# A change to a kernel

A Trainium2 kernel in raw Bass. Each change is traced through the code before it is run; then its result is given, and at the end why.

## The inputs

The reference program's inputs, by name, type and shape:

~~~text
x: float32 [64, 128, 128]
ctx_768: float32 [64, 77, 96]
L0_xattn_w_q: float32 [128, 1024]
L0_xattn_w_kv: float32 [96, 2048]
L0_xattn_w_out: float32 [1024, 128]
L0_xattn_b_out: float32 [128]
L0_ffn_router_w: float32 [8, 128]
L0_ffn_w1: float32 [8, 176, 128]
L0_ffn_w2: float32 [8, 128, 176]
L0_ffn_w3: float32 [8, 176, 128]
L0_ffn_sw1: float32 [176, 128]
L0_ffn_sw2: float32 [128, 176]
L0_ffn_sw3: float32 [176, 128]
~~~

## The kernel

This version passes the check below. Parts that the changes do not touch are left out, as marked.

~~~python
import numpy as np
import concourse.bass as bass
from concourse import mybir
from contextlib import ExitStack
NB, NQ, D = 64, 128, 128
NK, DC = 77, 96
H, DH = 16, 64
E, I = 8, 176
GB = 4
HK = H * NK
KR = 96
IC = I - 128
CG = 64
# ... lines 14 to 20 stand in the diff
TINY = 2.0 ** -60
BIG = 3.0e38
SX = 4096.0
CB = 8
# ... lines 25 to 39 left out
ROUTED = [g // 2 for g in PGRAN]
NR = sum(ROUTED)
NS = NB // GB
# ... lines 43 to 54 stand in the diff
                        mybir.dt.uint32, mybir.dt.int32)
    ACT, ALU, AX = mybir.ActivationFunctionType, mybir.AluOpType, mybir.AxisListType
    ds = bass.ds
    stack = ExitStack()
    with stack:
        def sb(name, shape, dt=F):
            return stack.enter_context(nc.sbuf_tensor(name, shape, dt))
        def bank(name):
            return stack.enter_context(nc.psum_tensor(name, [128, 512], F))
# ... lines 64 to 66 left out
        ys_d = [nc.dram_tensor(f"ys{p}", (PGRAN[p] * GRAN, D), F).ap() for p in range(NP)]
        xp_d = nc.dram_tensor("xp", (NB * NQ, 2 * D), HF).ap()
        X = sb("X", [128, NB, D])
        ctx_raw_t = sb("ctx_raw", [128, NB * NK])
        wv_hi = sb("wv_hi", [DC, H * DH], R)
        wv_lo = sb("wv_lo", [DC, H * DH], R)
        wo_hi = sb("wo_hi", [128, 8, D], HF)
        wo_lo = sb("wo_lo", [128, 8, D], HF)
        cg_hi = sb("cg_hi", [DC, GB * NK], R)
        cg_lo = sb("cg_lo", [DC, GB * NK], R)
        cv_hi = sb("cv_hi", [DC, 2, NK], R)
        cv_lo = sb("cv_lo", [DC, 2, NK], R)
# ... lines 79 to 83 left out
        v_hi = sb("v_hi", [KR, 2, H, DH + 1], HF)
        v_lo = sb("v_lo", [KR, 2, H, DH + 1], HF)
        O = sb("O", [128, 2, H * DH])
        O_hi = sb("O_hi", [128, H * DH], HF)
        O_lo = sb("O_lo", [128, H * DH], HF)
# ... lines 89 to 99 left out
        ident = sb("ident", [128, 128])
        hc = sb("hc", [128, 3, 128], HF)
        kc = sb("kc", [128, NKC])
        rw = sb("rw", [128, E])
# ... lines 104 to 113 stand in the diff
        lgc = sb("lgc", [128, 2, CB, E])
        pk = sb("pk", [128, 2, CB, E])
        rest = sb("rest", [128, CB, E])
# ... lines 117 to 122 left out
        prod = sb("prod", [128, 2, CB, E])
        pos = sb("pos", [128, NCH, 2 * CB], U)
        best = sb("best", [128, NCH, 2 * CB])
        posf = sb("posf", [128, NCH, 2 * CB])
        pos_y = sb("pos_y", [128, NCH, 2 * CB], U)
# ... lines 128 to 130 left out
        with ExitStack() as phase_a:
            def early(name, shape, dt=F):
                return phase_a.enter_context(nc.sbuf_tensor(name, shape, dt))
            a_hi = early("a_hi", [128, H * D], R)
            a_lo = early("a_lo", [128, H * D], R)
            G = early("G", [128, 2 * GB, H, NK])
# ... lines 137 to 147 left out
        siluC = sb("siluC", [128, 2, NT])
        HR = 3
        hA = sb("hA", [128, HR, NT])
# ... lines 151 to 156 stand in the diff
        wq_raw = O[0:DH, :, :].rearrange("p a n -> p (a n)")
        P_flat = P[:, :, :].rearrange("p a n -> p (a n)")
        wv_raw = P_flat[0:DC, 0:H * DH]
        X_flat = X[:, :, :].rearrange("p b n -> p (b n)")
        wk_raw = X_flat[0:DH, XP[2] * D:XP[2] * D + H * DC]
        w2_early = X_flat[:, XP[2] * D:XP[2] * D + 2 * WE]
        W13 = (E + 1) * (128 + CG)
        wo_raw = X_flat[:, XP[3] * D:XP[3] * D + H * DH]
        w1_raw = X_flat[:, XP[3] * D + H * DH:XP[3] * D + H * DH + W13]
        w3_raw = X_flat[:, XP[3] * D + H * DH + W13:XP[3] * D + H * DH + 2 * W13]
        G_flat = G[:, :, :, :].rearrange("p b h k -> p (b h k)")
        hid_h, tri_h, one_h = (hc[:, i, :] for i in range(3))
        SB = [bank(f"S{p}") for p in range(3)]
        QB = [bank(f"Q{p}") for p in range(2)]
# ... lines 171 to 177 stand in the diff
                 "a_G a_Vhi a_exp a_PThi a_Ohi a_xT a_cg a_cv a_x2h p_cv "
                 "d_max d_sub d_Vlo d_rec d_On d_PTlo d_res d_bn d_aggr d_cg d_tab d_step d_gate d_posy "
                 "p_ve p_rstd p_xb p_xln p_x2f p_x2lo p_lg p_M p_pos p_step p_Olo "
# ... lines 181 to 183 left out
        names += [f"sc{r}" for r in range(RING)] + [f"xp{r}" for r in range(4)] + [f"ga{r}" for r in range(YR)]
        s = {n: sem(n) for n in names}
        FIRST, LAST = -GB, NB + 1
# ... lines 187 to 192 left out
        def on(t, lo, hi):
            return lo <= t < hi
        def wait(eng, name, value):
            if value > 0:
                eng.wait_ge(s[name], value)
        def q_bank(j, c):
            return (5 * j + (0, 1, 3, 4)[c]) % 2
        def g_bank(t, k):
            if t < 0 and k == 3:
                return SB[(t - FIRST) % 3]
            return WB[(2, 0, 1, 0)[k]]
# ... lines 204 to 216 left out
        def scattered(eng, b):
            wait(eng, f"sc{b % RING}", 32 * (b // RING + 1))
# ... lines 219 to 232 left out
        def y_bank(m):
            return QB[1] if m > Y_TWO and m % 2 else WB[2]
# ... lines 235 to 247 left out
        for q in range(NS):
            ready = first_of(batch_part(q * GB) + 1) + LAG + 2
            free = max(free, ready) + PACE
# ... lines 251 to 255 left out
        def _(sp):
            for k, (lo, hi) in enumerate(((0, 4), (4, H))):
                sp.dma_start(wk_raw[:, lo * DC:hi * DC], wk_d[:, lo * DC:hi * DC]).then_inc(s[f"ld_qk{k}"], 16)
                sp.dma_start(wq_raw[:, lo * D:hi * D], wq_d[:, lo * D:hi * D]).then_inc(s[f"ld_qk{k}"], 16)
            for k, (lo, hi) in enumerate(CP):
# ... lines 261 to 271 stand in the diff
            sp.dma_start(w1_raw, w1_d).then_inc(s["ld_w1"], 16)
            sp.dma_start(w3_raw, w3_d).then_inc(s["ld_w3"], 16)
            sp.dma_start(kc[:, :], kc_d).then_inc(s["ld_kc"], 16)
            sp.dma_start(hc[:, :, :], hc_d).then_inc(s["ld_hc"], 16)
            def turn_heads(t):
                wait(sp, "s_out", t - 1)
                for name, half_, to, of in (("turn_hi", "a_Ohi", OT_hi, O_hi), ("turn_lo", "p_Olo", OT_lo, O_lo)):
                    sp.wait_ge(s[half_], 2 * t)
                    sp.dma_start(to[:, :, :], of[:, :], transpose=True).then_inc(s[name], 16)
# ... lines 281 to 286 left out
            def clear_edges(t):
                for p in range(NP):
                    i = t - TAB_SLOT[p] - TAB_PIECES + 2
                    if not on(i, 0, EDGE_SLOTS):
# ... lines 291 to 330 left out
            def store_out(i):
                k = ORDER[i]
                wait(sp, "e_X", i + 1)
# ... lines 334 to 345 stand in the diff
                if on(t, 1, NB + 1):
                    turn_heads(t)
                if on(t - 4, 0, NB):
# ... lines 349 to 355 left out
            for n in range(NI + LAG + 2):
                if on(n - LAG - 1, 0, NR):
# ... lines 358 to 362 left out
                if on(LAST + n - 8, LAST - 3, NB):
                    store_rows(LAST + n - 8)
            for i in OUT_ORDER:
                store_out(i)
            sp.wait_ge(s["st_out"], 16 * NS)
# ... lines 368 to 382 stand in the diff
                ins.then_inc(s["p_step"], 1)
                steps.append(1)
                pool.wait_ge(s["p_step"], len(steps))
# ... lines 386 to 390 left out
            def place(c, t):
# ... lines 392 to 394 left out
                step(pool.tensor_tensor(posx[:, :, :], now[:, T_RK:T_ALL].rearrange("p (b e) -> p b e", e=E),
                                        at.unsqueeze(1).broadcast_to([128, CB, E]), ALU.add))
                pool.tensor_tensor(base[:, c + 1, :], now[:, T_ALL:T_END], at, ALU.add).then_inc(s["p_base"], 1)
            def place_picks(c):
                for k in range(2):
                    step(pool.tensor_tensor(prod[:, k, :, :], pk[:, k, :, :], posx[:, :, :], ALU.mult))
                flat = prod[:, :, :, :].rearrange("p k b e -> p (k b) e")
# ... lines 402 to 406 left out
            def index(of, b, k):
                col = k * CB + b % CB
                return bass.IndirectOffsetOnAxis(ap=of[:, b // CB, col:col + 1], axis=0)
            def scatter(b, k):
                pool.indirect_dma_start(out=xs_d[batch_part(b)][:, :], out_offset=index(pos, b, k), in_=x2cat[:, b % RING, :],
                                        in_offset=None).then_inc(s[f"sc{b % RING}"], 16)
# ... lines 413 to 418 left out
            def x2_rows(t):
# ... lines 420 to 426 left out
                pool.tensor_scalar(x2f[:, b % 2, :], X[:, b, :], mv[:, k, 1, 0:1], rstd[:, k, 1:2],
                                   ALU.subtract, ALU.mult).then_inc(s["p_x2f"], 1)
            def x2_low(t):
                b = t - 4
                pool.wait_ge(s["a_x2h"], b + 1)
                pool.tensor_tensor(x2cat[:, b % RING, D:2 * D], x2f[:, b % 2, :], x2cat[:, b % RING, 0:D],
                                   ALU.subtract).then_inc(s["p_x2lo"], 1)
            def spread(t):
                lo, hi = 0 if t + 2 < NB else 1, 2 if t >= 3 else 1
                wait(pool, "d_aggr", t + 3)
                pool.tensor_scalar(ve[:, lo:hi], mv[:, t % 2, lo:hi, 1], EPS, 1.0 / (SX * SX), ALU.add, ALU.mult).then_inc(s["p_ve"], 1)
# ... lines 438 to 445 left out
            def x_loaded(eng, b):
                eng.wait_ge(s[f"ld_x{max(k for k in range(4) if XP[k] <= b)}"], 16)
            def O_low(t):
                for k in range(2):
# ... lines 450 to 452 left out
                    pool.tensor_tensor(O_lo[:, half_], O[:, (t + 1) % 2, half_], O_hi[:, half_], ALU.subtract).then_inc(s["p_Olo"], 1)
            def slot(t):
                if chunk_of(t, S_PLACE) is not None:
                    members(chunk_of(t, S_PLACE))
                if on(t, -1, NB - 1):
# ... lines 458 to 461 left out
                    pool.tensor_scalar(xln[:, (t + 1) % 2, :], X[:, t + 1, :], mv[:, k, 0, 0:1], rstd[:, k, 0:1],
                                       ALU.subtract, ALU.mult).then_inc(s["p_xln"], 1)
                    wait(pool, "a_cv", t + 2)
                    pool.tensor_tensor(cv_lo[:, (t + 1) % 2, :], ctx_raw[:, (t + 1) * NK:(t + 2) * NK],
                                       cv_hi[:, (t + 1) % 2, :].bitcast(F), ALU.subtract).then_inc(s["p_cv"], 1)
                if on(t - 4, 0, NB):
                    x2_rows(t)
                if on(t, 1, NB + 1):
                    if t == 1:
                        pool.wait_ge(s["ld_id"], 48)
                    x_loaded(pool, t - 1)
                    wait(pool, "d_res", t - 2)
                    pool.tensor_tensor(xb[:, (t + 1) % 2, :], X[:, t - 1, :], bo[:, :], ALU.add).then_inc(s["p_xb"], 1)
                if on(t, 1, NB + 1):
                    O_low(t)
                scatters(t)
                if on(t - 4, 0, NB):
                    x2_low(t)
                if on(t, -2, NB + 3):
                    spread(t)
                if on(t - 5, 0, NB):
                    logits_out(t)
                if chunk_of(t, S_PLACE) is not None:
# ... lines 485 to 503 stand in the diff
                        at = slice(0, CG) if w == 1 else slice(CG, 2 * CG)
                        pool.tensor_tensor(w13C["lo"][:, :, at], raw[:, WE:].rearrange("p (e n) -> p e n", n=CG),
                                           w13C["hi"][:, :, at], ALU.subtract).then_inc(s["w13_lo_done"], 1)
            for t in range(FIRST, LAST + 1):
# ... lines 508 to 528 left out
        def _(act):
            def context_high(t):
                act.wait_ge(s["ld_ctx0" if t == FIRST else "ld_ctx1"], 16)
# ... lines 532 to 534 left out
                act.activation(cg_hi[:, :], ctx_raw[:, ds((t + 4) * NK, GB * NK)], ACT.Copy).then_inc(s["a_cg"], 1)
            for q in range(4):
                act.wait_ge(s["a_mm"], q + 1)
                act.activation(a_hi[0:DC, q * 512:(q + 1) * 512], [*SB, QB[0]][q][0:DC, :], ACT.Copy,
# ... lines 539 to 544 stand in the diff
                if lo == 0:
                    wait(act, "s_S", 3 * t)
                if hi >= T_RK:
# ... lines 548 to 550 left out
                act.activation(xTm[:, (t + 1) % 2, lo:hi], x_bank(t)[:, lo:hi], ACT.Copy).then_inc(s["a_xT"], 1)
            def x2_high(t):
# ... lines 553 to 557 left out
                act.activation(x2cat[:, b % RING, 0:D], x2f[:, b % 2, :], ACT.Copy).then_inc(s["a_x2h"], 1)
            def slot(t):
                j = t % GB
                if on(t, -1, NB - 1):
                    wait(act, "s_V", 2 * t)
                    act.activation(cv_hi[:, (j + 1) % 2, :], ctx_raw[:, ds((t + 1) * NK, NK)], ACT.Copy).then_inc(s["a_cv"], 1)
                def v_high(k):
# ... lines 565 to 572 stand in the diff
                    act.activation(P[:, j % 2, lo * NK:hi * NK], P[:, j % 2, lo * NK:hi * NK], ACT.Exp).then_inc(s["a_exp"], 1)
                def g_out(k):
# ... lines 575 to 578 left out
                    act.activation(G[:, half_ * GB:half_ * GB + GB, 4 * j + k, :],
                                   g_bank(t, k)[:, 0:GB * NK].rearrange("p (b n) -> p b n", b=GB),
                                   ACT.Copy).then_inc(s["a_G"], 1)
                def pt_high(c):
# ... lines 583 to 587 left out
                    act.activation(pt_hi[0:NK, j % 2, c * 512:(c + 1) * 512], QB[q_bank(j, c)][0:NK, :],
                                   ACT.Copy).then_inc(s["a_PThi"], 1)
                def O_high(k):
# ... lines 591 to 594 left out
                    act.activation(O_hi[:, half_], O[:, (t + 1) % 2, half_], ACT.Copy).then_inc(s["a_Ohi"], 1)
                now, gon, old = on(t, 0, NB), on(t, FIRST, NB - GB), on(t, 1, NB + 1)
# ... lines 597 to 614 left out
                if on(t - 4, 0, NB):
                    x2_high(t)
                if gon:
                    g_out(3)
                if on(t + 1, FIRST, NB - GB) and j == GB - 1:
# ... lines 620 to 642 stand in the diff
                        act.activation(w13C["hi"][:, :, at], raw[:, WE:].rearrange("p (e n) -> p e n", n=CG),
                                       ACT.Copy).then_inc(s["w13_hi_done"], 1)
                if t == NB - 1:
                    act.wait_ge(s["ld_w2"], 16)
                    wait(act, "s_G", 4 * NB)
                    act.activation(w2[:, :], w2_raw[:, :], ACT.Copy, scale=fs[:, 10:11]).then_inc(s["w2_done"], 1)
            for t in range(FIRST, LAST + 1):
                slot(t)
            def gate_C(n):
                wait(act, "f_C", n + 1)
                wait(act, "e_hC", n - 1)
                act.activation(siluC[0:IC, n % 2, :], WB[1][0:IC, :], ACT.Silu, scale=fs[0:IC, 11:12]).then_inc(s["g_sC"], 1)
            def gate_A(n):
                wait(act, "f_A", n + 1)
                wait(act, "e_hA", n - 1)
                act.activation(siluA[:, n % 2, :], SB[n % 2][:, :], ACT.Silu, scale=fs[:, 11:12]).then_inc(s["g_sA"], 1)
            def result_out(m):
# ... lines 660 to 662 left out
                act.activation(ysb[:, m % 3, :], y_bank(m)[:, :], ACT.Copy).then_inc(s["g_y"], 1)
            for n in range(NI + LAG + 2):
                if on(n - LAG - 1, 0, NR):
# ... lines 666 to 672 left out
        def _(dve):
            def context_low(t):
                wait(dve, "a_cg", (t + 8) // GB)
                dve.tensor_tensor(cg_lo[:, :], ctx_raw[:, ds((t + 4) * NK, GB * NK)], cg_hi[:, :].bitcast(F),
# ... lines 677 to 685 stand in the diff
                                         a_hi[0:DC, q * 512:(q + 1) * 512].bitcast(F), ALU.mult,
                                         ALU.subtract).then_inc(s["a_lo_done"], 1)
                if q == 0:
                    dve.wait_ge(s["amax_zero"], 1)
                    largest_of(0)
                if q == 1:
# ... lines 692 to 748 stand in the diff
                dve.scalar_tensor_tensor(X[:, t - 2, :], WB[2][:, 0:D], so[:, 4:5], xb[:, t % 2, :], ALU.mult,
                                         ALU.add).then_inc(s["d_res"], 1)
            def moments(t):
# ... lines 752 to 754 left out
                if one:
                    dve.wait_ge(s[f"ld_x{max(k for k in range(4) if XP[k] <= t + 2)}"], 16)
                    last = dve.bn_stats(bn[:, 0, :], X[:, t + 2, :])
                if two:
                    wait(dve, "d_res", t - 2)
                    last = dve.bn_stats(bn[:, 1, :], X[:, t - 3, :])
# ... lines 761 to 774 left out
            def best_of(of, c, k):
                top_k = best[:, c, k * CB:(k + 1) * CB]
                step(dve.tensor_reduce(top_k, of, AX.X, ALU.max))
                step(dve.tensor_tensor(eqs[:, :, :], of, top_k.unsqueeze(2).broadcast_to([128, CB, E]), ALU.is_equal))
                step(dve.tensor_tensor(eqs[:, :, :], eqs[:, :, :],
                                       kc[:, K_RANK:K_RANK + CB * E].rearrange("p (b e) -> p b e", e=E), ALU.mult))
# ... lines 781 to 784 left out
            def choose(c, piece):
# ... lines 786 to 797 left out
                if piece == 3:
                    first_of_ties(1).then_inc(s["d_pick"], 1)
                    dve.tensor_scalar(best[:, c, :], best[:, c, :], fs[:, 15:16], None, ALU.mult).then_inc(s["d_gate"], 1)
            def tables(p, piece):
# ... lines 802 to 840 left out
                if piece == 7:
                    step(dve.tensor_tensor(cnt, cum, n, ALU.subtract))
                    step(dve.scalar_tensor_tensor(cnt, cnt, float(GRAN), k[:, K_CAP:K_CAP + E], ALU.mult, ALU.subtract))
                if piece == 8:
                    step(dve.tensor_copy(step_e[:, 0:1], cnt[:, 0:1]))
                    dve.tensor_tensor(step_e[:, 1:E], cnt[:, 1:E], cnt[:, 0:E - 1], ALU.subtract).then_inc(s["d_tab"], 1)
                if piece == 9:
                    dve.wait_ge(s["d_tab"], p + 1)
                    step(dve.tensor_tensor(shift, flat.unsqueeze(2).broadcast_to([128, wide, E]),
                                           k[:, K_CAP:K_CAP + E].unsqueeze(1).broadcast_to([128, wide, E]), ALU.is_ge))
                if piece == 10:
                    step(dve.tensor_tensor(shift, shift, step_e.unsqueeze(1).broadcast_to([128, wide, E]), ALU.mult))
                if piece == 11:
                    step(dve.tensor_reduce(f[:, 0:wide], shift, AX.X, ALU.add))
                    dve.tensor_tensor(pos_y[:, lo:hi, :].rearrange("p c i -> p (c i)"), flat, f[:, 0:wide], ALU.add).then_inc(s["d_posy"], 1)
            def slot(t):
                j = t % GB
                def piece_max(p):
                    lo, hi = SP[p]
                    wait(dve, "s_S", 3 * t + p + 1)
                    dve.tensor_reduce(top[:, j % 2, lo:hi], SB[p][:, 0:(hi - lo) * NK].rearrange("p (h k) -> p h k", k=NK),
                                      AX.X, ALU.max).then_inc(s["d_max"], 1)
                def piece_sub(p):
                    lo, hi = SP[p]
                    wait(dve, "d_max", 3 * t + p + 1)
                    if p == 0:
                        wait(dve, "s_PT", 4 * (t - 1))
                        if t in (0, 1):
                            dve.wait_ge(s["wv_lo_done"], 1)
                    dve.tensor_tensor(P[:, j % 2, lo * NK:hi * NK].rearrange("p (h k) -> p h k", k=NK),
                                      SB[p][:, 0:(hi - lo) * NK].rearrange("p (h k) -> p h k", k=NK),
                                      top[:, j % 2, lo:hi].unsqueeze(2).broadcast_to([128, hi - lo, NK]),
# ... lines 873 to 881 stand in the diff
                def sums(p):
                    lo, hi = OP[p]
                    wait(dve, "s_O", 3 * (t - 1) + p + 1)
                    dve.reciprocal(rec[:, (j + 1) % 2, lo:hi].unsqueeze(2), piece(p)[:, :, DH:DH + 1]).then_inc(s["d_rec"], 1)
                def normed(p):
# ... lines 887 to 889 left out
                    dve.tensor_tensor(O[:, (j + 1) % 2, lo * DH:hi * DH].rearrange("p (h n) -> p h n", n=DH),
                                      piece(p)[:, :, 0:DH],
                                      rec[:, (j + 1) % 2, lo:hi].unsqueeze(2).broadcast_to([128, hi - lo, DH]),
                                      ALU.mult).then_inc(s["d_On"], 1)
                def pt_low(c):
                    wait(dve, "a_PThi", 4 * t + c + 1)
                    dve.tensor_tensor(pt_lo[0:NK, j % 2, c * 512:(c + 1) * 512], QB[q_bank(j, c)][0:NK, :],
# ... lines 897 to 908 stand in the diff
                    sums(0); sums(1); normed(0); sums(2); normed(1); normed(2)
                if on(t, 0, NB):
                    pt_low(0); pt_low(1)
                if on(t, -2, NB + 3):
                    moments(t)
# ... lines 914 to 939 stand in the diff
            for t in range(FIRST, LAST + 1):
                slot(t)
# ... lines 942 to 947 left out
            def hidden_C(n):
# ... lines 949 to 953 left out
                dve.scalar_tensor_tensor(hC[0:IC, n % HR, :], WB[1][CG:CG + IC, :], fs[CG:CG + IC, 12:13], siluC[0:IC, n % 2, :],
                                         ALU.mult, ALU.mult).then_inc(s["e_hC"], 1)
            def hidden_A(n):
# ... lines 957 to 959 left out
                dve.scalar_tensor_tensor(hA[:, n % HR, :], (SB[2], WB[0])[n % 2][:, :], fs[:, 12:13], siluA[:, n % 2, :],
                                         ALU.mult, ALU.mult).then_inc(s["e_hA"], 1)
            def X4(q):
                return X[:, q * GB:(q + 1) * GB, :].rearrange("p b n -> p (b n)")
            def shared_add(i):
# ... lines 965 to 968 left out
                dve.scalar_tensor_tensor(X4(q), y_bank(NR + i)[:, :], fs[:, 14:15], X4(q), ALU.mult, ALU.add).then_inc(s["e_X"], 1)
            def add_gathered(q):
# ... lines 971 to 975 left out
                for k in range(2):
                    col = k * CB + q * GB % CB
                    gate = best[:, q * GB // CB, col:col + GB].unsqueeze(2).broadcast_to([128, GB, D])
                    dve.tensor_tensor(rows[k].rearrange("p (i n) -> p i n", n=D), rows[k].rearrange("p (i n) -> p i n", n=D), gate,
                                      ALU.mult).then_inc(s["e_add"], 1)
# ... lines 981 to 998 left out
        def _(pe):
# ... lines 1000 to 1010 left out
            def project(t):
                if on(t, FIRST, NB - GB):
                    wait(pe, "a_G", 4 * (t + 4) + 1)
                wait(pe, "d_res", t - 2)
                if t == 2:
                    pe.wait_ge(s["wo_lo_done"], 1)
                wait(pe, "turn_hi", 16 * (t - 1))
                wait(pe, "turn_lo", 16 * (t - 1))
                for c in range(8):
                    pe.matmul(WB[2][:, 0:D], OT_hi[:, c, :], wo_hi[:, c, :], start=(c == 0), stop=False)
                    pe.matmul(WB[2][:, 0:D], OT_hi[:, c, :], wo_lo[:, c, :], start=False, stop=False)
                    last = pe.matmul(WB[2][:, 0:D], OT_lo[:, c, :], wo_hi[:, c, :], start=False, stop=(c == 7))
                last.then_inc(s["s_out"], 1)
            def turn(t):
# ... lines 1025 to 1030 left out
                if x:
                    wait(pe, "p_xln", t + 2)
                    if t == -1:
                        pe.wait_ge(s["ld_id"], 48)
                    last = pe.transpose(to[:, 0:NQ], xln[:, (t + 1) % 2, :], ident[:, :])
                if x2:
                    wait(pe, "p_x2f", t - 3)
                    last = pe.transpose(to[:, T_X2:T_LG], x2f[:, t % 2, :], ident[:, :])
# ... lines 1039 to 1041 left out
                if pre:
# ... lines 1043 to 1047 left out
                    pe.matmul(to[:, T_RK:T_ALL], tri_h, flat, start=True, stop=False)
                    for i in range(1, CB):
                        pe.matmul(to[:, T_RK + i * E:T_ALL], one_h, flat[:, 0:(CB - i) * E], start=False, stop=(i == CB - 1))
# ... lines 1051 to 1056 stand in the diff
                    wait(pe, "a_xT", t + 1)
                    wait(pe, "a_G", 4 * (t - j) + 16)
                    half_ = (t // GB) % 2
                    for p, (lo, hi) in enumerate(SP):
                        wait(pe, "d_On", 3 * (t - 2) + p + 1)
                        pe.matmul(SB[p][:, 0:(hi - lo) * NK], xTm[:, j % 2, 0:NQ],
                                  G_flat[:, ds((half_ * GB + j) * HK + lo * NK, (hi - lo) * NK)],
                                  start=True, stop=True).then_inc(s["s_S"], 1)
                def values(k):
                    wait(pe, "p_cv", t + 1)
                    if k == 0:
                        wait(pe, "a_G", 4 * (t + 4) if on(t, FIRST, NB - GB) else 4 * NB)
                        if t >= NB - GB:
                            wait(pe, "d_Vlo", 2 * t)
                    if t == 0:
                        pe.wait_ge(s["wv_lo_done"], 1)
                        pe.wait_ge(s["a_G"], 16)
                    cols = slice(k * 512, (k + 1) * 512)
                    three(WB[k][0:NK, :], cv_hi[:, j % 2, :], cv_lo[:, j % 2, :], wv_hi[:, cols],
                          wv_lo[:, cols]).then_inc(s["s_V"], 1)
                def g_piece(k):
                    if k == 0:
                        wait(pe, "d_cg", (t + 8) // GB)
                        wait(pe, "d_res", t - 2)
                        wait(pe, "a_G", 4 * (t + 3) + 1)
                        if t < 0:
                            pe.wait_ge(s["a_lo_done"], t - FIRST + 1)
                    elif k < 3:
                        if on(t, 0, NB):
                            wait(pe, "d_Vlo", 2 * t + k)
                        else:
                            wait(pe, "a_G", 4 * (t + 3) + k + 1)
                    elif t < 0:
                        pe.wait_ge(s["a_lo_done"], 4)
                        wait(pe, "a_G", 4 * (t + 2))
                    else:
                        wait(pe, "a_G", 4 * (t + 4) + 2)
                    h = 4 * j + k
                    three(g_bank(t, k)[:, 0:GB * NK], a_hi[0:DC, h * D:(h + 1) * D], a_lo[0:DC, h * D:(h + 1) * D],
                          cg_hi[:, :], cg_lo[:, :]).then_inc(s["s_G"], 1)
                def pv(p):
                    lo, hi = OP[p]
                    b = (j + 1) % 2
                    if on(t, 0, NB):
# ... lines 1101 to 1103 left out
                    if p == 0:
                        wait(pe, "d_PTlo", 4 * t)
                        wait(pe, "d_Vlo", 2 * t)
                        if t == 1:
                            pe.wait_ge(s["ones_set"], 2)
                    for i, h in enumerate(range(lo, hi)):
                        out = SB[p][:, i * (DH + 1):(i + 1) * (DH + 1)]
                        ph, pl = (w[0:KR, b, h * NQ:(h + 1) * NQ] for w in (pt_hi, pt_lo))
                        pe.matmul(out, ph, v_hi[:, b, h, :], start=True, stop=False)
                        pe.matmul(out, ph, v_lo[:, b, h, :], start=False, stop=False)
                        last = pe.matmul(out, pl, v_hi[:, b, h, :], start=False, stop=True)
                    last.then_inc(s["s_O"], 1)
                def p_turn(c):
# ... lines 1117 to 1121 left out
                    for i in range(4):
                        h = 4 * c + i
                        last = pe.transpose(QB[q_bank(j, c)][0:NK, i * NQ:(i + 1) * NQ],
                                            P[:, j % 2, h * NK:(h + 1) * NK], ident[:, :])
                    last.then_inc(s["s_PT"], 1)
                now, gon, old = on(t, 0, NB), on(t, FIRST, NB - GB), on(t, 1, NB + 1)
# ... lines 1128 to 1139 left out
                if gon:
                    g_piece(2)
                if on(t, 2, LAST):
# ... lines 1143 to 1150 stand in the diff
                slot(t)
            def rows_turn(n):
                rows_loaded(pe, n)
# ... lines 1154 to 1178 left out
            def up_C(n, pieces_n):
# ... lines 1180 to 1183 left out
                if n == 0:
                    pe.wait_ge(s["d_Vlo"], 2 * NB)
# ... lines 1186 to 1188 left out
                up(WB[1], wC["hi"], wC["lo"], n, pieces_n).then_inc(s["f_C"], 1)
# ... lines 1190 to 1194 left out
            def up_B(n, pieces_n):
                wait(pe, "e_hA", n - 1)
                up((SB[2], WB[0])[n % 2], w13A[3, "hi"], w13A[3, "lo"], n, pieces_n).then_inc(s["f_B"], 1)
# ... lines 1198 to 1233 left out
def kernel(x, ctx_768, L0_xattn_w_q, L0_xattn_w_kv, L0_xattn_w_out, L0_xattn_b_out, L0_ffn_router_w,
# ... lines 1235 to 1244 left out
    third = np.concatenate([w2, sw2[None]]).transpose(0, 2, 1)
# ... lines 1246 to 1281 left out
~~~

## The check

Each version is built for the chip and then run in the instruction-level simulator with its race detector on. The run must end, and the outputs must be finite and agree with the reference within bounds. A version can fail by a data race, a semaphore race, a deadlock, NaN or inf, wrong values, a read of memory that it has not written, or a refusal by the build. The simulator fills memory that was never written with NaN and refuses most reads of bytes that still belong to an earlier tile.

## Change 1, to the kernel above

~~~diff
--- before.py
+++ after.py
@@ -14,7 +14,7 @@
 SP = [(0, 6), (6, 12), (12, 16)]
 CP = [(0, GB), (GB, 34), (34, NB)]
 OP = [(0, 6), (6, 11), (11, 16)]
-XP = [0, 4, 8, 28, NB]
+XP = [0, 4, 11, 29, NB]
 EPS = 1e-5
 VBOOST = 128.0
 WBOOST = 16384.0
@@ -43,12 +43,14 @@
 NI = NR + NS
 WE = (E + 1) * 128
 LAG = 2
+T_AMAX, T_POW = 320, 456
 T_X2 = 128
 T_LG = T_X2 + 128
 T_RK = T_LG + E
 T_ALL = T_RK + CB * E
 T_END = T_ALL + E
 S_CHOOSE, S_PLACE, S_SCATTER = CB + 5, CB + 9, CB + 11
+S_AMAX, S_W13 = 8, 11
 def program(nc, x_d, ctx_d, wq_d, wk_d, wv_d, wo_d, bo_d, rw_d, w1_d, w3_d, w2_d,
             ident_d, kc_d, hc_d, zero_d, out_d):
     F, R, HF, U, I32 = (mybir.dt.float32, mybir.dt.float32r, mybir.dt.float16,
@@ -104,10 +106,10 @@
         w13A = {(w, k): sb(f"w{w}A_{k}", [128, WE], HF) for w in (1, 3) for k in ("hi", "lo")}
         w13C = {k: sb(f"wC_{k}", [128, E + 1, 128], HF) for k in ("hi", "lo")}
         amax = sb("amax", [128, 4])
-        amall = sb("amall", [128, 4])
-        amax_o = sb("amax_o", [128, 2])
-        amax_f = sb("amax_f", [128, 4])
-        amall_f = sb("amall_f", [128, 4])
+        am3 = sb("am3", [128, 4])
+        amax_f = sb("amax_f", [128, 3, 3])
+        am3_f = sb("am3_f", [128, 4])
+        low3 = sb("low3", [4, 2])
         sc = sb("sc", [128, 8])
         so = sb("so", [128, 5])
         fs = sb("fs", [128, 24])
@@ -151,6 +153,7 @@
         hC = sb("hC", [128, HR, NT])
         xT = sb("xT", [128, 2, 2, NT], HF)
         xg_late = sb("xg_late", [128, XG - XG_EARLY, GB * 2 * D], HF)
+        wide3 = prod[:, :, :, :].rearrange("p k b e -> p (k b e)")
         Yr = w2_raw[:, 0:YR * 2 * GB * D].rearrange("p (r k n) -> p r k n", r=YR, k=2)
         ctx_raw = ctx_raw_t[0:DC, :]
         tabf = ctx_raw_t[:, 0:256 + max(PART) * 2 * E]
@@ -171,7 +174,7 @@
         WB = [bank(f"W{p}") for p in range(3)]
         names = ("ld_x0 ld_x1 ld_x2 ld_x3 ld_ctx0 ld_ctx1 ld_ctx2 ld_qk0 ld_qk1 ld_wv ld_wo ld_w1 ld_w3 ld_id "
                  "ld_w2e ld_w2 ld_kc ld_hc zs zx0 zx1 zx2 st_out "
-                 "amax_zero amax_done amax_all scale_step wv_lo_done amax_o_done amax_o_all wo_step "
+                 "amax_zero amax_done amax_all m_turn m_low m_wide m_pow scale_step wv_lo_done "
                  "wo_hi_done wo_lo_done a_mm a_hi_done a_lo_done wv_hi_done half_set ones_set pt_zero "
                  "amax_f_done amax_f_all f_step w13_scaled w13_hi_done w13_lo_done w2_done hC_zero "
                  "s_S s_V s_G s_O s_PT s_out s_xT turn_hi turn_lo "
@@ -261,11 +264,12 @@
                 sp.dma_start(ctx_raw[:, lo * NK:hi * NK], ctx_d[:, lo * NK:hi * NK]).then_inc(s[f"ld_ctx{k}"], 16)
                 if k == 0:
                     sp.dma_start(wv_raw, wv_d).then_inc(s["ld_wv"], 16)
-            sp.dma_start(X[:, 0:XP[1], :], x_d[:, 0:XP[1], :]).then_inc(s["ld_x0"], 16)
-            sp.dma_start(ident[:, :], ident_d).then_inc(s["ld_id"], 16)
+                    sp.dma_start(X[:, 0:XP[1], :], x_d[:, 0:XP[1], :]).then_inc(s["ld_x0"], 16)
+                    sp.dma_start(ident[:, :], ident_d).then_inc(s["ld_id"], 16)
+                if k == 1:
+                    sp.dma_start(wo_raw, wo_d).then_inc(s["ld_wo"], 16)
             sp.dma_start(bo[:, :], bo_d).then_inc(s["ld_id"], 16)
             sp.dma_start(rw[:, :], rw_d).then_inc(s["ld_id"], 16)
-            sp.dma_start(wo_raw, wo_d).then_inc(s["ld_wo"], 16)
             sp.dma_start(X[:, XP[1]:XP[2], :], x_d[:, XP[1]:XP[2], :]).then_inc(s["ld_x1"], 16)
             sp.wait_ge(s["a_mm"], 4)
             sp.dma_start(w2_early, w2_d).then_inc(s["ld_w2e"], 16)
@@ -334,12 +338,12 @@
                 wait(sp, "e_add", 4 * (k + 1))
                 sp.dma_start(out_d[:, k * GB:(k + 1) * GB, :], X[:, k * GB:(k + 1) * GB, :]).then_inc(s["st_out"], 16)
             for t in range(1, LAST + 1):
-                if t == 2:
-                    sp.wait_ge(s["amax_f_done"], 1)
+                if t == 4:
+                    sp.wait_ge(s["amax_f_done"], 3)
                     sp.dma_start(X[:, XP[2]:XP[3], :], x_d[:, XP[2]:XP[3], :]).then_inc(s["ld_x2"], 16)
                     for p in range(NP):
                         sp.dma_start(xs_d[p][E * CAP:E * CAP + E * GRAN, :], zero_d).then_inc(s["zs"], 16)
-                if t == 12:
+                if t == 18:
                     sp.wait_ge(s["w13_lo_done"], 4)
                     sp.wait_ge(s["wo_lo_done"], 1)
                     sp.dma_start(X[:, XP[3]:, :], x_d[:, XP[3]:, :]).then_inc(s["ld_x3"], 16)
@@ -368,15 +372,15 @@
         @block.gpsimd
         def _(pool):
             pool.memset(half[:, :], -0.5).then_inc(s["half_set"], 1)
-            pool.memset(amax[:, :], 0.0).then_inc(s["amax_zero"], 1)
+            pool.memset(am3[:, :], 0.0).then_inc(s["amax_zero"], 1)
             pool.memset(v_lo[:, :, :, :], 0.0).then_inc(s["ones_set"], 1)
             pool.memset(v_hi[:, :, :, :], 1.0).then_inc(s["ones_set"], 1)
             pool.wait_ge(s["ones_set"], 2)
             for pt in (pt_hi, pt_lo):
                 pool.memset(pt[64:KR, :, :].rearrange("p a n -> p (a n)").bitcast(F), 0.0).then_inc(s["pt_zero"], 1)
             pool.wait_ge(s["pt_zero"], 2)
-            pool.wait_ge(s["amax_done"], 4)
-            nc.gpsimd.partition_all_reduce(amall[:, :], amax[:, :], 128, bass.bass_isa.ReduceOp.max).then_inc(s["amax_all"], 1)
+            pool.wait_ge(s["wv_hi_done"], 1)
+            pool.tensor_tensor(wv_lo[:, :], wv_raw, wv_hi[:, :].bitcast(F), ALU.subtract).then_inc(s["wv_lo_done"], 1)
             pool.wait_ge(s["half_set"], 1)
             steps = []
             def step(ins):
@@ -485,19 +489,11 @@
                     place(chunk_of(t, S_PLACE), t)
                 if chunk_of(t, S_PLACE + 1) is not None:
                     place_picks(chunk_of(t, S_PLACE + 1))
-                if t == 1:
-                    pool.wait_ge(s["amax_o_done"], 1)
-                    nc.gpsimd.partition_all_reduce(amax_o[:, 1:2], amax_o[:, 0:1], 128,
-                                                   bass.bass_isa.ReduceOp.max).then_inc(s["amax_o_all"], 1)
-                if t == 4:
-                    pool.wait_ge(s["amax_f_done"], 3)
-                    nc.gpsimd.partition_all_reduce(amall_f[:, 0:3], amax_f[:, 0:3], 128,
-                                                   bass.bass_isa.ReduceOp.max).then_inc(s["amax_f_all"], 1)
-                if on(t, 7, 11):
-                    w = 1 if t < 9 else 3
+                if on(t, S_W13 + 2, S_W13 + 6):
+                    w = 1 if t < S_W13 + 4 else 3
                     raw = w1_raw if w == 1 else w3_raw
-                    pool.wait_ge(s["w13_hi_done"], t - 6)
-                    if t in (7, 9):
+                    pool.wait_ge(s["w13_hi_done"], t - S_W13 - 1)
+                    if t in (S_W13 + 2, S_W13 + 4):
                         pool.tensor_tensor(w13A[w, "lo"][:, :], raw[:, 0:WE], w13A[w, "hi"][:, :],
                                            ALU.subtract).then_inc(s["w13_lo_done"], 1)
                     else:
@@ -539,6 +535,8 @@
                                scale=DH ** -0.5 / SX).then_inc(s["a_hi_done"], 1)
                 if q == 1:
                     context_high(FIRST)
+            act.wait_ge(s["ld_wv"], 16)
+            act.activation(wv_hi[:, :], wv_raw, ACT.Copy).then_inc(s["wv_hi_done"], 1)
             def turn_out(t):
                 lo, hi = turn_cols(t)
                 act.wait_ge(s["s_xT"], turn_count(t))
@@ -565,8 +563,11 @@
                     wait(act, "s_V", 2 * t + k + 1)
                     if k == 0:
                         wait(act, "s_O", 3 * (t - 1))
+                    if t == 0:
+                        act.wait_ge(s["scale_step"], 3)
                     act.activation(v_hi[0:NK, j % 2, 8 * k:8 * k + 8, 0:DH],
-                                   WB[k][0:NK, :].rearrange("p (h n) -> p h n", h=8), ACT.Copy).then_inc(s["a_Vhi"], 1)
+                                   WB[k][0:NK, :].rearrange("p (h n) -> p h n", h=8), ACT.Copy,
+                                   scale=sc[0:NK, 6:7]).then_inc(s["a_Vhi"], 1)
                 def exps(p):
                     lo, hi = SP[p]
                     wait(act, "d_sub", 3 * t + p + 1)
@@ -620,23 +621,19 @@
                     context_high(t + 1)
                 if now:
                     pt_high(2); pt_high(3)
-                if t == FIRST + 2:
-                    act.wait_ge(s["scale_step"], 7)
-                    act.wait_ge(s["ld_wv"], 16)
-                    act.activation(wv_hi[:, :], wv_raw, ACT.Copy, scale=sc[0:DC, 4:5]).then_inc(s["wv_hi_done"], 1)
-                if t == 1:
-                    act.wait_ge(s["wo_step"], 4)
+                if t == 0:
+                    act.wait_ge(s["scale_step"], 6)
                     act.activation(wo_hi[:, :, :], wo_raw.rearrange("p (c n) -> p c n", c=8), ACT.Copy,
                                    scale=so[:, 3:4]).then_inc(s["wo_hi_done"], 1)
-                if t in (5, 7):
+                if t in (S_W13, S_W13 + 2):
                     act.wait_ge(s["f_step"], 4)
-                    raw, k = (w1_raw, 0) if t == 5 else (w3_raw, 1)
+                    raw, k = (w1_raw, 0) if t == S_W13 else (w3_raw, 1)
                     act.activation(raw, raw, ACT.Copy, scale=fs[:, 8 + k:9 + k]).then_inc(s["w13_scaled"], 1)
-                if on(t, 6, 10):
-                    w = 1 if t < 8 else 3
+                if on(t, S_W13 + 1, S_W13 + 5):
+                    w = 1 if t < S_W13 + 3 else 3
                     raw = w1_raw if w == 1 else w3_raw
                     act.wait_ge(s["w13_scaled"], 1 if w == 1 else 2)
-                    if t in (6, 8):
+                    if t in (S_W13 + 1, S_W13 + 3):
                         act.activation(w13A[w, "hi"][:, :], raw[:, 0:WE], ACT.Copy).then_inc(s["w13_hi_done"], 1)
                     else:
                         at = slice(0, CG) if w == 1 else slice(CG, 2 * CG)
@@ -677,9 +674,11 @@
                                   ALU.subtract).then_inc(s["d_cg"], 1)
             def largest_of(k):
                 dve.wait_ge(s["ld_wv" if k == 3 else f"ld_ctx{k}"], 16)
-                data = wv_raw if k == 3 else ctx_raw[:, CP[k][0] * NK:CP[k][1] * NK]
-                dve.tensor_reduce(amax[0:DC, k:k + 1], data, AX.X, ALU.max,
-                                  apply_absolute_value=True).then_inc(s["amax_done"], 1)
+                if k == 3:
+                    out, data = am3[0:DC, 1:2], wv_raw
+                else:
+                    out, data = amax[0:DC, k:k + 1], ctx_raw[:, CP[k][0] * NK:CP[k][1] * NK]
+                dve.tensor_reduce(out, data, AX.X, ALU.max, apply_absolute_value=True).then_inc(s["amax_done"], 1)
             for q in range(4):
                 dve.wait_ge(s["a_hi_done"], q + 1)
                 dve.scalar_tensor_tensor(a_lo[0:DC, q * 512:(q + 1) * 512], [*SB, QB[0]][q][0:DC, :], DH ** -0.5 / SX,
@@ -692,57 +691,56 @@
                     context_low(FIRST)
                 if q == 2:
                     largest_of(3)
+            def largest_set():
+                largest_of(1)
+                dve.wait_ge(s["ld_wo"], 16)
+                dve.tensor_reduce(am3[:, 2:3], wo_raw, AX.X, ALU.max, apply_absolute_value=True).then_inc(s["amax_done"], 1)
+                largest_of(2)
+                dve.wait_ge(s["amax_done"], 5)
+                dve.tensor_reduce(am3[0:DC, 0:1], amax[0:DC, 0:3], AX.X, ALU.max).then_inc(s["amax_all"], 1)
+            def powers(n):
+                dve.wait_ge(s["m_turn"], n)
+                dve.tensor_reduce(low3[0:3, 0:1], WB[2][0:3, T_AMAX:T_AMAX + 128], AX.X, ALU.max).then_inc(s["m_low"], 1)
+                dve.wait_ge(s["m_low"], 2 * n - 1)
+                dve.tensor_scalar(low3[0:3, 1:2], low3[0:3, 0:1], TINY, None, ALU.max).then_inc(s["m_low"], 1)
+                dve.wait_ge(s["m_low"], 2 * n)
+                dve.tensor_scalar(wide3[0:3, :].bitcast(U), low3[0:3, 1:2].bitcast(U).broadcast_to([3, 128]), 0x7F800000, None,
+                                  ALU.bitwise_and).then_inc(s["m_wide"], 1)
             def scales():
-                largest_of(1)
-                largest_of(2)
-                dve.wait_ge(s["amax_all"], 1)
-                dve.tensor_reduce(sc[:, 0:1], amall[:, 0:3], AX.X, ALU.max).then_inc(s["scale_step"], 1)
-                dve.tensor_copy(sc[:, 1:2], amall[:, 3:4]).then_inc(s["scale_step"], 1)
+                dve.wait_ge(s["m_pow"], 1)
+                dve.tensor_copy(sc[:, 0:3], WB[2][:, T_POW:T_POW + 3]).then_inc(s["scale_step"], 1)
+                dve.wait_ge(s["scale_step"], 1)
+                dve.reciprocal(sc[:, 3:6], sc[:, 0:3]).then_inc(s["scale_step"], 1)
                 dve.wait_ge(s["scale_step"], 2)
-                dve.tensor_scalar(sc[:, 0:2], sc[:, 0:2], TINY, None, ALU.max).then_inc(s["scale_step"], 1)
-                dve.wait_ge(s["scale_step"], 3)
-                dve.tensor_scalar(sc[:, 2:4].bitcast(U), sc[:, 0:2].bitcast(U), 0x7F800000, None,
-                                  ALU.bitwise_and).then_inc(s["scale_step"], 1)
+                dve.tensor_scalar(sc[:, 6:7], sc[:, 3:4], sc[:, 4:5], VBOOST, ALU.mult, ALU.mult).then_inc(s["scale_step"], 1)
+                dve.tensor_scalar(sc[:, 7:8], sc[:, 0:1], sc[:, 1:2], 1.0 / VBOOST, ALU.mult, ALU.mult).then_inc(s["scale_step"], 1)
                 dve.wait_ge(s["scale_step"], 4)
-                dve.tensor_scalar(sc[:, 5:6], sc[:, 2:3], sc[:, 3:4], 1.0 / VBOOST, ALU.mult, ALU.mult).then_inc(s["scale_step"], 1)
-                dve.reciprocal(sc[:, 6:8], sc[:, 2:4]).then_inc(s["scale_step"], 1)
+                dve.tensor_scalar(so[:, 4:5], sc[:, 2:3], sc[:, 7:8], 1.0 / WBOOST, ALU.mult, ALU.mult).then_inc(s["scale_step"], 1)
+                dve.tensor_scalar(so[:, 3:4], sc[:, 5:6], WBOOST, None, ALU.mult).then_inc(s["scale_step"], 1)
                 dve.wait_ge(s["scale_step"], 6)
-                dve.tensor_scalar(sc[:, 4:5], sc[:, 6:7], sc[:, 7:8], VBOOST, ALU.mult, ALU.mult).then_inc(s["scale_step"], 1)
-            def scale_out():
-                dve.wait_ge(s["amax_o_all"], 1)
-                dve.tensor_scalar(so[:, 0:1], amax_o[:, 1:2], TINY, None, ALU.max).then_inc(s["wo_step"], 1)
-                dve.wait_ge(s["wo_step"], 1)
-                dve.tensor_scalar(so[:, 1:2].bitcast(U), so[:, 0:1].bitcast(U), 0x7F800000, None,
-                                  ALU.bitwise_and).then_inc(s["wo_step"], 1)
-                dve.wait_ge(s["wo_step"], 2)
-                dve.reciprocal(so[:, 2:3], so[:, 1:2]).then_inc(s["wo_step"], 1)
-                dve.wait_ge(s["wo_step"], 3)
-                dve.tensor_scalar(so[:, 3:4], so[:, 2:3], WBOOST, None, ALU.mult).then_inc(s["wo_step"], 1)
-                dve.tensor_scalar(so[:, 4:5], so[:, 1:2], sc[:, 5:6], 1.0 / WBOOST, ALU.mult, ALU.mult).then_inc(s["wo_step"], 1)
-                dve.wait_ge(s["wo_step"], 5)
             def ffn_largest(k):
-                name, data = (("ld_w2e", w2_early), ("ld_w1", w1_raw), ("ld_w3", w3_raw))[k]
-                col = (2, 0, 1)[k]
+                name, data = (("ld_w2e", w2_early), ("ld_w1", w1_raw), ("ld_w3", w3_raw))[k // 3]
+                group, third = (2, 0, 1)[k // 3], data.shape[1] // 3
                 dve.wait_ge(s[name], 16)
-                dve.tensor_reduce(amax_f[:, col:col + 1], data, AX.X, ALU.max,
+                dve.tensor_reduce(amax_f[:, group, k % 3:k % 3 + 1], data[:, k % 3 * third:(k % 3 + 1) * third], AX.X, ALU.max,
                                   apply_absolute_value=True).then_inc(s["amax_f_done"], 1)
+                if k == 8:
+                    dve.wait_ge(s["amax_f_done"], 9)
+                    dve.tensor_reduce(am3_f[:, 0:3], amax_f[:, :, :], AX.X, ALU.max).then_inc(s["amax_f_all"], 1)
             def ffn_scales():
-                dve.wait_ge(s["amax_f_all"], 1)
-                dve.tensor_scalar(fs[:, 0:3], amall_f[:, 0:3], TINY, None, ALU.max).then_inc(s["f_step"], 1)
+                dve.wait_ge(s["m_pow"], 2)
+                dve.tensor_copy(fs[:, 0:3], WB[2][:, T_POW:T_POW + 3]).then_inc(s["f_step"], 1)
                 dve.wait_ge(s["f_step"], 1)
-                dve.tensor_scalar(fs[:, 0:3].bitcast(U), fs[:, 0:3].bitcast(U), 0x7F800000, None,
-                                  ALU.bitwise_and).then_inc(s["f_step"], 1)
-                dve.wait_ge(s["f_step"], 2)
                 dve.reciprocal(fs[:, 4:7], fs[:, 0:3]).then_inc(s["f_step"], 1)
+                dve.tensor_scalar(fs[:, 11:12], fs[:, 0:1], 1.0 / (WBOOST * SX), None, ALU.mult).then_inc(s["f_step"], 1)
                 dve.wait_ge(s["f_step"], 3)
                 dve.tensor_scalar(fs[:, 8:11], fs[:, 4:7], WBOOST, None, ALU.mult).then_inc(s["f_step"], 1)
-                dve.tensor_scalar(fs[:, 11:12], fs[:, 0:1], 1.0 / (WBOOST * SX), None, ALU.mult).then_inc(s["f_step"], 1)
                 dve.tensor_scalar(fs[:, 12:13], fs[:, 4:5], 0.5 / (WBOOST * SX), None, ALU.mult).then_inc(s["f_step"], 1)
                 dve.tensor_scalar(fs[:, 13:14], fs[:, 0:1], fs[:, 1:2], 2.0 / WBOOST, ALU.mult, ALU.mult).then_inc(s["f_step"], 1)
-                dve.wait_ge(s["f_step"], 7)
+                dve.wait_ge(s["f_step"], 6)
                 dve.tensor_scalar(fs[:, 14:15], fs[:, 13:14], fs[:, 2:3], None, ALU.mult).then_inc(s["f_step"], 1)
                 dve.tensor_scalar(fs[:, 15:16], fs[:, 13:14], fs[:, 2:3], 1.0 / SX, ALU.mult, ALU.mult).then_inc(s["f_step"], 1)
-                dve.wait_ge(s["f_step"], 9)
+                dve.wait_ge(s["f_step"], 8)
             def residual(t):
                 wait(dve, "s_out", t - 1)
                 wait(dve, "p_xb", t - 1)
@@ -873,9 +871,9 @@
                                       ALU.subtract).then_inc(s["d_sub"], 1)
                 def v_low(k):
                     wait(dve, "a_Vhi", 2 * t + k + 1)
-                    dve.tensor_tensor(v_lo[0:NK, j % 2, 8 * k:8 * k + 8, 0:DH],
-                                      WB[k][0:NK, :].rearrange("p (h n) -> p h n", h=8),
-                                      v_hi[0:NK, j % 2, 8 * k:8 * k + 8, 0:DH], ALU.subtract).then_inc(s["d_Vlo"], 1)
+                    dve.scalar_tensor_tensor(v_lo[0:NK, j % 2, 8 * k:8 * k + 8, 0:DH],
+                                             WB[k][0:NK, :].rearrange("p (h n) -> p h n", h=8), sc[0:NK, 6:7],
+                                             v_hi[0:NK, j % 2, 8 * k:8 * k + 8, 0:DH], ALU.mult, ALU.subtract).then_inc(s["d_Vlo"], 1)
                 def piece(p):
                     lo, hi = OP[p]
                     return SB[p][:, 0:(hi - lo) * (DH + 1)].rearrange("p (h n) -> p h n", n=DH + 1)
@@ -897,12 +895,10 @@
                                       pt_hi[0:NK, j % 2, c * 512:(c + 1) * 512], ALU.subtract).then_inc(s["d_PTlo"], 1)
                 if on(t, 3, NB + 3):
                     residual(t - 1)
+                if t == 0:
+                    scales()
                 if on(t, 0, NB):
                     piece_max(0); piece_max(1); piece_sub(0); piece_max(2); piece_sub(1); piece_sub(2)
-                if t == 2:
-                    dve.wait_ge(s["wo_hi_done"], 1)
-                    dve.scalar_tensor_tensor(wo_lo[:, :, :], wo_raw.rearrange("p (c n) -> p c n", c=8), so[:, 3:4],
-                                             wo_hi[:, :, :], ALU.mult, ALU.subtract).then_inc(s["wo_lo_done"], 1)
                 if on(t, 0, NB):
                     v_low(0); v_low(1)
                 if on(t, 1, NB + 1):
@@ -914,26 +910,25 @@
                 for piece_ in range(4):
                     if chunk_of(t, S_CHOOSE + piece_) is not None:
                         choose(chunk_of(t, S_CHOOSE + piece_), piece_)
+                if t == -1:
+                    largest_set()
+                    powers(1)
                 if on(t + 1, FIRST, NB - GB) and j == GB - 1:
                     context_low(t + 1)
                 if on(t, 0, NB):
                     pt_low(2); pt_low(3)
-                if t == FIRST:
-                    scales()
                 if t == 0:
-                    dve.wait_ge(s["ld_wo"], 16)
-                    dve.tensor_reduce(amax_o[:, 0:1], wo_raw, AX.X, ALU.max,
-                                      apply_absolute_value=True).then_inc(s["amax_o_done"], 1)
+                    ffn_largest(0); ffn_largest(1)
                 if t == 1:
-                    scale_out()
-                if on(t, 1, 4):
-                    ffn_largest(t - 1)
-                if t == 4:
+                    dve.wait_ge(s["wo_hi_done"], 1)
+                    dve.scalar_tensor_tensor(wo_lo[:, :, :], wo_raw.rearrange("p (c n) -> p c n", c=8), so[:, 3:4],
+                                             wo_hi[:, :, :], ALU.mult, ALU.subtract).then_inc(s["wo_lo_done"], 1)
+                if on(t, 2, S_AMAX + 1):
+                    ffn_largest(t)
+                if t == S_AMAX + 1:
+                    powers(2)
+                if t == S_AMAX + 2:
                     ffn_scales()
-                if t == FIRST + 3:
-                    dve.wait_ge(s["wv_hi_done"], 1)
-                    dve.scalar_tensor_tensor(wv_lo[:, :], wv_raw, sc[0:DC, 4:5], wv_hi[:, :].bitcast(F), ALU.mult,
-                                             ALU.subtract).then_inc(s["wv_lo_done"], 1)
                 for p in range(NP):
                     if on(t - TAB_SLOT[p], 0, TAB_PIECES):
                         tables(p, t - TAB_SLOT[p])
@@ -1051,6 +1046,16 @@
                     for i in range(CB):
                         last = pe.matmul(to[:, T_ALL:T_END], one_h, mh[:, i, :], start=(i == 0), stop=(i == CB - 1))
                 last.then_inc(s["s_xT"], 1)
+            def amax_turn(n, of, ready):
+                pe.wait_ge(s[ready], 1)
+                if n == 2:
+                    wait(pe, "m_wide", 1)
+                pe.transpose(WB[2][0:3, T_AMAX:T_AMAX + 128], of[:, 0:3], ident[:, :]).then_inc(s["m_turn"], 1)
+            def amax_spread(n):
+                pe.wait_ge(s["m_wide"], n)
+                if n == 2:
+                    pe.wait_ge(s["scale_step"], 1)
+                pe.matmul(WB[2][:, T_POW:T_POW + 3], wide3[0:3, :], ident[0:3, 0:3], start=True, stop=True).then_inc(s["m_pow"], 1)
             def slot(t):
                 j = t % GB
                 def scores():
@@ -1143,8 +1148,16 @@
                     project(t)
                 if any(turns(t)):
                     turn(t)
+                if t == -1:
+                    amax_turn(1, am3, "amax_all")
+                if t == S_AMAX + 1:
+                    amax_turn(2, am3_f, "amax_f_all")
+                if t == S_AMAX + 2:
+                    amax_spread(2)
                 if gon:
                     g_piece(3)
+                if t == -1:
+                    amax_spread(1)
                 if now:
                     p_turn(2); p_turn(3)
             for t in range(FIRST, LAST):
~~~

### Trace

1. Hunks in order.
- `XP` becomes 0, 4, 11, 29, 64: staging regions inside `X`.
- `T_AMAX`=320, `T_POW`=456, `S_AMAX`=8, `S_W13`=11.
- `am3`, `amax_f` [128,3,3], `am3_f`, `low3` replace `amall` and others; `wide3` aliases `prod`.
- Semaphores `m_turn m_low m_wide m_pow` are new; the `*_all` reductions on GpSimd, `amax_o_*` and `wo_step` go.
- SP issues `x0`, `ident` and `wo` earlier; `ld_x2` moves to t=4 and `ld_x3` to t=18.
- Pool zeroes `am3` and computes `wv_lo`; `w13` low parts move to t=13..16.
- ACT writes `wv_hi` unscaled before the slots; `v_high` scales by `sc[6:7]`; `wo_hi` moves to t=0, `w13` to t=11..15.
- DVE gets `largest_set`, `powers`, new `scales`, nine `ffn_largest` parts, and a scaled `v_low`.
- PE gets `amax_turn` and `amax_spread`, both in bank `WB[2]`.

2. Do the staging regions still fit? WE = 9·128 = 1152, so `w2_early` is 1408..3712, and XP[3]·128 = 3712. W13 = 9·192 = 1728, so wo, w1 and w3 run 3712+1024+3456 = 8192 = 64·128. Both fits are exact. `wk_raw` ends at 1408+1536 = 2944, and `w2_early` is loaded after `a_mm` 4. `X[:, 4:11]` ends at 1408, which touches neither.

3. Is `w2_early` read before x2 overwrites it? k=0,1 run at t=0 and k=2 at t=2, so `amax_f_done` 3 covers group w2. SP waits 3 at t=4, and batch 11 is first read by `moments(9)`. For x3, SP at t=18 waits `w13_lo_done` 4, the last posted at t=16; batch 29 is first needed at t=27. That leaves time and no cycle.

4. w13 counts. ACT scales w1 at 11 and w3 at 13, and writes hi at 12, 13, 14, 15. Pool at 13 waits `t - S_W13 - 1` = 1, at 16 waits 4. `f_step` 4 is the increment of `fs[:, 8:11]`: copy 1, reciprocal 2, col 11 is 3, then 4. The w1 and w3 maxima were taken earlier on DVE. These agree.

5. First maxima. `amax_done` rises for ctx0, wv, ctx1, wo, ctx2: 5, and the wait is 5. `am3` is zeroed before `largest_of(0)` through `amax_zero`, so rows 96..127 are defined. The transpose of [128,3] gives [3,128] in columns 320..447. `powers(1)` expects m_low 1 then 2; `powers(2)` expects 3 then 4. The matmul has K=3, M=128, N=3 with identity, giving each power of two exactly on all partitions. 2·8·8 = 128 columns, so `wide3` has the right width. Operands are fp32 in SBUF and the output is in PSUM, legal for TensorE.

6. Does `prod` clash? `place_picks` starts around slot S_PLACE+1 = 18, while `amax_spread(2)` reads at t=10. `powers(2)` rewrites `wide3` after `scales()` observed `m_pow` 1. No overlap is visible.

7. Scale arithmetic. V was ctx·wv·VBOOST/(c·w) through `wv_hi`; it now gets `sc[6:7]`, written at `scale_step` 3. ACT waits 3 at t=0, and DVE's `scales()` ends at 6 before `v_low`. `wo_hi` waits 6, which includes `so[:,3:4]`. The values are preserved.

8. Deadlock? At t=-1 DVE `powers(1)` waits for PE `m_turn`. PE reaches it after `g_piece(2)` (a_G 11, from t=-2) and `turn` (p_xln). DVE's `context_low(0)` comes later, but PE at t=-1 needs `d_cg` 1 only. `amax_spread(1)` waits `m_wide`, already issued before `context_low(0)`. `wv_lo` on Pool waits ACT's pre-slot write. No cycle among printed lines.

9. `WB[2]` at t=9 and 10. `project(9)` waits `a_G` 53, so ACT's read of that slot's `g_piece(0)` is closed. `amax_turn(2)` follows; DVE reads after `m_turn` 2, then residual(9) runs in slot 10. `project(10)` waits `d_res` 8, so `amax_spread(2)` follows that read. DVE copies `T_POW` before residual(10), and `g_piece(0)` at t=11 waits `d_res` 9. The second round is ordered.

10. `WB[2]` at t=-1 lacks `project`. `g_bank(-1,0)` is `WB[2]`, read by ACT's `g_out(0)`, which raises `a_G` to 13. What does PE observe before `amax_turn(1)`? `g_piece(0)` waits 9, `g_piece(1)` 10, `g_piece(2)` 11. `turn` waits `p_xln` and `ld_id`. `amax_turn` waits `amax_all`, from DVE instructions that wait on loads and their own counts. No printed line gives 13. `turn`'s lines 1025 to 1030 are left out, as is `x_bank`. The bytes are disjoint (0..307 against 320..447), yet bank and quadrant 0 are shared; the Trainium skill's PSUM page says two engines in one bank × quadrant at once raise a collision even at disjoint columns, and asks for guarding by bank.

11. `WB[2]` at t=0. `scales()` on DVE reads `WB[2][:, 456:459]` on all partitions after `m_pow` 1. PE's next writer is `g_piece(0)` at t=0: `d_cg` 2, `d_res` -2 (no wait), `a_G` 13, no `a_lo_done`. `d_cg` 2 comes from `context_low(0)`, issued on DVE just before slot 0, whose first printed work is this copy. So the increment that frees PE leaves the copy still outstanding. The order of `g_piece(0)` within lines 1128 to 1139 is left out; only a preceding `p_turn`, `g_piece(1)` or the like would bring in DVE work after `scales()`. The guard `scale_step` 1 exists only under `n == 2`.

12. Would space or operands fail? Small tiles replace small tiles. `low3[0:3]` and `wide3[0:3]` start at partition 0. The bitwise op is between uint32 views as before. Nothing is refused.

13. Weighing: arithmetic, counts and staging close. The first unguarded place is `amax_turn(1)` in `WB[2]` against ACT's `g_out(0)`, then DVE's `T_POW` copy against `g_piece(0)` of t=0. Both are bank conflicts on disjoint columns, so the forecast is a race report; doubt remains over the left-out waits and over how strictly unordered accesses with disjoint bytes are judged.

Verdict before the run: it fails with a data race (chance of passing: 42 in 100).

### Result

The version failed with a data race.

~~~text
PsumBankConflict: PSUM bank conflict (core 0): PE WRITE(W2) and the earlier Activation READ(W2) both use PSUM bank 7, partitions 0-31, and nothing orders them: the earlier instruction is Activation instruction #20 and engine PE is only synchronized with Activation instructions through #17.
Prior Instruction I-5506 : ACT Activation wait:S[s_G]>=13 out=[dt.float32@G_set+924:[[9856, 128], [1232, 4], [1, 77]]] in=[dt.float32@W2_set:[[512, 128], [1, 308]], 0, 1, 0] func=ActivationFunctionType.Copy  update:S[a_G]++1
Current Instruction I-13741 :  PE Matmult wait:S[amax_all]>=1 out=[dt.float32@W2_set+320:[[512, 3], [1, 128]]] in=[dt.float32@ident_set:[[128, 128], [1, 128]], dt.float32@am3_set:[[4, 128], [1, 3]]] start_tensor_calc=True stop_tensor_calc=True is_transpose=True tile_size=(128, 32) tile_position=(0, 0)  update:S[m_turn]++1
~~~

## Trying a fix

Step 10 found it: PE's `m_turn` transpose writes W2 columns 320..447 after only `amax_all`; Activation #20 reads columns 0..307, raising `a_G` to 13, and PE had observed through #17. `amax_turn(1)` needs 13. Step 11's `T_POW` read likewise needs `scale_step` 1 before `g_piece(0)`.

~~~diff
--- before.py
+++ after.py
@@ -1051,4 +1051,6 @@
                 if n == 2:
                     wait(pe, "m_wide", 1)
+                else:
+                    wait(pe, "a_G", 13)
                 pe.transpose(WB[2][0:3, T_AMAX:T_AMAX + 128], of[:, 0:3], ident[:, :]).then_inc(s["m_turn"], 1)
             def amax_spread(n):
@@ -1087,4 +1089,6 @@
                         if t < 0:
                             pe.wait_ge(s["a_lo_done"], t - FIRST + 1)
+                        if t == 0:
+                            pe.wait_ge(s["scale_step"], 1)
                     elif k < 3:
                         if on(t, 0, NB):
~~~

`a_G` 13 closes Activation's read before the transpose; its producer `g_piece(0)` of t=-1 stands earlier on PE, so no cycle shows. `scale_step` 1 closes DVE's copy before t=0 reuses W2; it depends on `m_pow` 1, issued in PE's previous slot. Later increments follow on the same engine, so both counts are unambiguous. The remaining risk is a second fault in left-out lines or the relocated weight loads, which the first stop could have hidden. Chance of passing: 80 in 100.

The patched version passed the check.

The run confirms that both waits together pass the check without deadlock; the patched version was not run on a chip. The first wait cures the reported conflict. The second is not proven: no run tested it alone, and step 11's race rests partly on left-out lines. The call of `g_piece(0)` is left out too, but the pass bears out that it "stands earlier on PE" at t=-1. At worst the second wait adds order, holding `g_piece(0)` of t=0 behind DVE's copy. The change itself stays whole.

## Why change 1 failed

Two engines that touch one PSUM bank in one 32-partition quadrant must be ordered, whatever the columns; the Trainium skill's PSUM page and the checker agree. Before the change the maxima were reduced by `partition_all_reduce` on GpSimd between SBUF tiles, so they made no PSUM access that needed a guard.

A chip could meet the fault too: if the accesses overlap, the page gives `PSUM_COLLISION`, status 1004 and mostly wrong data for the reader.

The trace in hindsight. The forecast of a data race was right, and step 10 decided it.

The result settles the doubts of steps 10 and 13: the left-out lines of `turn` bring no wait that orders the read, and disjoint bytes are judged a conflict.

Step 11's second fault, the `T_POW` copy against `g_piece(0)` of t=0, was never shown by a run and rests partly on left-out lines 1128 to 1139. The patched version closes it either way, since `g_piece(0)` now waits for `scale_step` 1 at t=0. Step 6 leans on left-out lines for the other uses of `prod`.

To carry over. When a small matmul or transpose borrows spare columns of a PSUM bank already in rotation, list every other engine's accesses before and after it in the same bank and 32-partition quadrants, and find the waits, direct or through other engines, that order each, in the first slots too, where the usual `project` waits are absent.
